# A change to a kernel

A Trainium2 kernel in raw Bass for eight cores. Each change is traced through the code before it is run; then its result is given, and at the end why.

## The inputs

From the reference program:

~~~python
kernel_name = 'mk_macaron_d1_jaxref_1024_4c98e2'
~~~

The reference program's inputs, by name, type and shape, before any split over the cores:

~~~text
L0_attn_x: float32 [8, 2048, 1024]
L0_attn_W_qkv: float32 [1024, 3072]
L0_attn_b_qkv: float32 [3072]
L0_attn_A_qkv: float32 [1024, 8]
L0_attn_B_qkv: float32 [8, 3072]
L0_attn_W_proj: float32 [1024, 1024]
L0_attn_b_proj: float32 [1024]
L0_attn_A_proj: float32 [1024, 8]
L0_attn_B_proj: float32 [8, 1024]
L0_ffn_cn_w1: float32 [1024, 1024]
L0_ffn_cn_b1: float32 [1024]
L0_ffn_cn_w2: float32 [1024, 512]
L0_ffn_cn_b2: float32 [512]
L0_ffn_cn_w3: float32 [512, 256]
L0_ffn_cn_b3: float32 [256]
L0_ffn_cn_w4: float32 [256, 1]
L0_ffn_cn_b4: float32 [1]
L0_ffn_gc_w1: float32 [1024, 512]
L0_ffn_gc_b1: float32 [512]
L0_ffn_gc_w2: float32 [512, 256]
L0_ffn_gc_b2: float32 [256]
L0_ffn_gc_w3: float32 [256, 1]
L0_ffn_gc_b3: float32 [1]
L0_ffn_adaptive_range: float32 [1]
~~~

## The kernel

This version passes the check below. Parts that the changes do not touch are left out, as marked.

~~~python
import numpy as np
import concourse.bass as bass
import concourse.mybir as mybir
from concourse.bass_utils import run_bass_kernel_spmd
F32 = mybir.dt.float32
BF16 = mybir.dt.bfloat16
I32 = mybir.dt.int32
AF = mybir.ActivationFunctionType
ALU = mybir.AluOpType
AX = mybir.AxisListType
SBUF_BASE = 16512
SBUF_END = 229376
N_CORES = 8
T = 2048
D = 1024
CH = 8
TL = 128
NT = 16
SL = 256
NSL = 8
QBL = 512
NQB = 4
KT = 16
H = 16
NPP = NQB * CH
TABLE_LN_EXP = 6
TABLE_GELU = 10
COL_B1, COL_A1, COL_GT, COL_T0, COL_GB3, COL_B4 = range(6)
RSQRT_SEED = 1597463007.0
class Sems:
    def __init__(self, nc):
        self.nc = nc
        self.by_name = {}
    def __call__(self, name):
        if name not in self.by_name:
            self.by_name[name] = self.nc.alloc_semaphore(name)
        return self.by_name[name]
def uv(s, *ps):
    return [("uv", s, p) for p in ps] if s < NSL else []
LAST = (NSL - 1, 2)
def net(s, c, fill=((), (), ())):
    return [("l2", s, c), *fill[0], ("l3", s, c), *fill[1], ("l4", s, c), *fill[2]]
def mid_order():
    yield from mid_head()
    for half in range(2):
        for b in (0, 1):
            for i in range(half, 8, 2):
                yield "mv", b, i
                if half and b and i == 3:
                    yield "low", 2
                if half and b and i in (1, 5):
                    yield ("selk" if i == 1 else "selq"), 0
    for b in (2, 3):
        for p in range(CH):
            yield "mk", b, p
            if b == 2 and p in (2, 6):
                yield ("selk" if p == 2 else "selq"), 1
        for p in range(CH):
            yield "mq", b, p
            if p == 3:
                yield "selk", b
        for i in range(8):
            yield "mv", b, i
            if b == 2 and i == 4:
                yield "low", 3
            if i == 3:
                yield "selq", b
def mid_head():
    for b in (0, 1):
        yield "low", b
        for p in range(CH):
            yield "mk", b, p
    for b in (0, 1):
        for p in range(CH):
            yield "mq", b, p
OUT = {x: i for i, x in enumerate(x for x in mid_order() if x[0] in ("mk", "mq", "mv"))}
TAIL = {8: (1, 1, 1, 1, 2, 2, 2, 2, 2), 9: (1, 1, 2, 2, 3, 13), 10: (1, 1, 1)}
LATE = 2
HEAD = list(mid_order())[:sum(sum(gaps) for gaps in TAIL.values())]
FIRST = sum(x[0] in ("mk", "mq", "mv") for x in HEAD)
BANK = {j: 512 * (j % 4) if j < FIRST else (0, 512, 1024, 1536, 3072)[(j - FIRST) % 5] for j in range(24 * NQB)}
BEHIND = {j: max((i for i in range(j) if BANK[i] == BANK[j]), default=-1) for j in BANK}
def tail_fill(t):
    n = sum(sum(TAIL[u]) for u in TAIL if u < t)
    for k in TAIL[t]:
        yield HEAD[n:n + k]
        n += k
def tensor_turn(f, t):
# ... lines 89 to 97 left out
    if f == "f1" and t in TAIL:
        gaps = list(tail_fill(t))
        for i, (s, c) in enumerate(nets):
            yield from net(s, c, gaps[3 * i:3 * i + 3])
        return
# ... lines 103 to 236 left out
def sync_turn(f, t):
    if 0 <= t - 3 < NSL and (t - 3, 2) != LAST:
        yield from [("h", t - 3, 2, 0), ("h", t - 3, 2, 1)]
    if t < NSL:
        yield "h", t, 0, 0
    if 0 <= t - 1 < NSL:
        yield from [("h", t - 1, 1, 0), ("h", t - 1, 1, 1)]
    if t < NSL:
        yield "h", t, 0, 1
    if f == "f1" and 0 <= t - 4 < NSL:
        yield from [("n2x", 2 * t - 8), ("n2x", 2 * t - 7)]
# ... lines 248 to 260 left out
def places(steps):
    return {x: i for i, x in enumerate(steps)}
ST = ("f1", "f2")
NET = {f: places(x[1:] for x in tensor_order(f) if x[0] == "l2") for f in ST}
ZED = {f: places(x[1:] for x in vector_order(f) if x[0] == "z") for f in ST}
IN_PLACE = (NSL - 2, 2)
IN_ZT = {f: [x for x in ZED[f] if x != IN_PLACE] for f in ST}
BEFORE = {f: {b: a for a, b in zip(IN_ZT[f], IN_ZT[f][1:])} for f in ST}
USE = {f: places((x[1], x[2] - 1) if x[0] == "z" else (x[1], 2) for x in vector_order(f) if x[0] in ("z", "out")) for f in ST}
GEL = {f: [{x[1:3]: n + 1 for n, x in enumerate(x for x in scalar_order(f) if x[0] == "g" and x[3] == i)}
           for i in range(2)] for f in ST}
NETS = {f: list(NET[f]) for f in ST}
def build_program():
    nc = bass.Bass("TRN2", target_bir_lowering=False)
    sem = Sems(nc)
    def din(name, shape):
        return nc.dram_tensor(name, list(shape), F32, kind="ExternalInput").ap()
# ... lines 278 to 284 left out
    BBq = din("BBq", [128, D])
    Wpj = din("Wpj", [128, CH * D])
    ApT = din("ApT", [8, D])
    Bpj = din("Bpj", [8, D])
    cw1 = din("cw1", [2, 8, 128, 512])
    cw2 = din("cw2", [8, 128, 512])
    cw3 = din("cw3", [2, 128, 512])
    gw1 = din("gw1", [8, 128, 512])
    gw2 = din("gw2", [2, 128, 512])
    y = nc.dram_tensor("y", [NT, 2, 128, 512], F32, kind="ExternalOutput").ap()
    x1d = nc.dram_tensor("x1d", [NT, 2, 128, 512], F32, kind="Internal").ap()
    x2d = nc.dram_tensor("x2d", [NT, 2, 128, 512], F32, kind="Internal").ap()
    def rows(dram):
        return dram.rearrange("b p f -> p b f")
    def cut(sb):
        return sb.rearrange("p (b f) -> p b f", f=512)
    def at(name, shape, dtype, off):
        size = int(np.prod(shape[1:])) * mybir.dt.size(dtype)
        assert SBUF_BASE + off + size <= SBUF_END, (name, off, size)
        return nc.alloc_sbuf_tensor_at(name, list(shape), dtype, offset=SBUF_BASE + off)
    class Region:
        def __init__(self, start, end):
            self.off, self.end = start, end
        def new(self, name, shape, dtype):
            t = at(name, shape, dtype, self.off)
            self.off += (int(np.prod(shape[1:])) * mybir.dt.size(dtype) + 31) // 32 * 32
            assert self.off <= self.end, name
            return t
    KB1 = 1024
    rc = Region(0, 3392)
    cols = rc.new("cols", [128, 8], F32)
    cpool = rc.new("cpool", [128, 8], F32)
    ones_c = rc.new("ones_c", [128, 64], BF16)
    selq = rc.new("selq", [128, 128], BF16)
    biasP = rc.new("biasP", [128, H // 2], F32)
    sq32 = rc.new("sq32", [32, 32], F32)
    sq32b = rc.new("sq32b", [32, 32], F32)
    bmax = rc.new("bmax", [16, 8], F32)
    pk = rc.new("pk", [128, 19], F32)
    w4b = rc.new("w4b", [128, 2], BF16)
    gw3rep = rc.new("gw3rep", [128, 2 * 128], BF16)
    gcs = rc.new("gcs", [128, NT * CH], F32)
    gcsum = rc.new("gcsum", [128, CH], F32)
    gcbf = rc.new("gcbf", [128, CH], BF16)
    hg1 = rc.new("hg1bf", [128, 4], BF16)
# ... lines 330 to 355 left out
    b2s, b3s, gb1s, gb2s, w4c, gw3c, ar, b4, gb3 = [
        pk[:, lo:hi] for lo, hi in ((0, 4), (4, 6), (6, 10), (10, 12), (12, 14), (14, 16), (16, 17), (17, 18), (18, 19))]
    def kb(name, shape, dtype, off):
        return at(name, shape, dtype, 3392 + int((off - 4) * KB1))
    XT = kb("XT", [128, NQB * CH * QBL], BF16, 4)
    WO = {"f1": (36, 44), "f2": (106, 114)}
    wcn1 = {f: [kb(f + "wcn1_%d" % h, [128, 4 * D], BF16, WO[f][h]) for h in range(2)] for f in ST}
    wneg = {f: kb(f + "wneg", [128, 4 * D], BF16, 52) for f in ST}
    wcn2 = kb("wcn2", [128, CH * 512], BF16, 60)
# ... lines 365 to 367 left out
    UVO = {"f1": (74, 90, 106, 122), "f2": (138, 154, 74, 170)}
    UV = {f: [kb(f + "uv%d" % i, [128, 4 * D], F32, UVO[f][i]) for i in range(4)] for f in ST}
    ZO = {"f1": 138, "f2": 186}
    zt = {f: [kb(f + "zt%d" % i, [128, D], F32, ZO[f] + 4 * i) for i in range(2)] for f in ST}
    HO = {"f1": 146, "f2": 122}
    hb = {f: [kb(f + "hb%d" % i, [128, D], BF16, HO[f] + 2 * i) for i in range(4)] for f in ST}
    HTO = {"f1": 154, "f2": 36}
    hT = {f: [kb(f + "hT%d" % i, [128, CH * SL], BF16, HTO[f] + 4 * i) for i in range(4)] for f in ST}
    XLO = {"f1": (170, 174, 178, 182), "f2": (194, 198, 90, 94)}
    xl = {f: [kb(f + "xl%d" % i, [128, D], F32, XLO[f][i]) for i in range(4)] for f in ST}
    OTO = {"f1": 186, "f2": 98}
# ... lines 379 to 383 left out
    GWO = {"f1": (122, 130), "f2": (170, 178)}
# ... lines 385 to 390 left out
    NXP = len(xnp)
# ... lines 392 to 396 left out
    KB = [kb("K%d" % b, [128, CH * QBL], BF16, o) for b, o in enumerate((36, 44, 170, 186))]
    QB = [kb("Q%d" % b, [128, CH * QBL], BF16, o) for b, o in enumerate((106, 114, 178, 194))]
    vals = kb("vals", [128, KT * D], BF16, 138)
    tq = [kb("tq%d" % i, [128, QBL], BF16, 52 + i) for i in range(2)]
    sqs = [kb("sqs0", [128, 4 * QBL], BF16, 122), kb("sqs1", [128, 4 * QBL], BF16, 70)]
    Ball = kb("Ball", [128, D], BF16, 206)
    ones_f = kb("ones_f", [1, 128], F32, 126)
    wpf = kb("wpf", [128, CH * D], F32, 4)
    Wp = kb("Wp", [128, CH * D], BF16, 74)
    PT = [kb("PT%d" % i, [128, 2 * QBL], BF16, 122 + 2 * i) for i in range(4)]
    rec = [kb("rec%d" % i, [128, QBL], F32, 202 + 2 * i) for i in range(2)]
    ApT_sb = kb("ApT_sb", [8, D], BF16, 70)
    Bp_sb = kb("Bp_sb", [8, D], BF16, 72)
    BP = kb("BP", [128, D], F32, 130)
    xr = [kb("xr%d" % i, [128, D], F32, o) for i, o in enumerate((90, 94, 102, 44, 48))]
    xn3 = [kb("xn3_%d" % i, [128, D], BF16, 98 + 2 * i) for i in range(2)]
    PS = nc.alloc_psum_tensor("PS", [128, 4096], F32)
    consts = (1e-5, 0.125, 2.0, 0.5, 1.0 / D, -0.5)
    for i, cv in enumerate(consts):
        nc.const_aps.register(F32, cv, cpool[:, i:i + 1])
    def col(i):
        return cols[:, i:i + 1]
    def w1_at(kc, m):
        return (m // 2) * 2048 + kc * 256 + (m % 2) * 128
    def xt_tile(t):
        b, o = t // 4, (t % 4) * TL
        return XT[:, b * 4096:(b + 1) * 4096].rearrange("p (c t) -> p c t", c=CH)[:, :, o:o + TL]
    def xt_chunk(t, kc):
        o = (t // 4) * 4096 + kc * QBL + (t % 4) * TL
        return XT[:, o:o + TL]
    def pairs(buf, s):
        return buf[:, 2 * s:2 * s + 2]
    def one(buf, t):
        return buf[:, t:t + 1]
    LNO = {"f1": 1, "n2": 2, "f2": 3}
    NTP = 6
    LOADS_B1 = {"f1": 1, "f2": 2}
    def wait_xt(eng, t, stage):
        if stage == "f1" and t < NTP:
            eng.wait_ge(sem("xe"), t + 1)
        else:
            eng.wait_ge(sem("xT%d" % t), 16 * (LNO[stage] - (t < NTP)))
    def load_global_weights(eng, f):
        eng.dma_start(cut(wgc1[f][:]), rows(gw1)).then_inc(sem(f + "gw"), 16)
        eng.dma_start(cut(wgc2[f][:]), rows(gw2)).then_inc(sem(f + "gw"), 16)
    FFN_GW = 16 * 2
    L2B = (2048, 2560)
    L3B, STB = 3072, 3584
    GCB = STB + 128
    L4B = L3B
    TPB = (2048, 1024)
    HPB = 2048
    def v_weights(f, kc, h):
        j = (kc + 4) % 8
        if 2 <= j < 6:
            return wneg[f][:, h * 2048 + (j - 2) * 512:h * 2048 + (j - 1) * 512]
        return wcn1[f][h][:, j * 512:(j + 1) * 512]
    def pe_ffn(pe, f):
        for what, *of in tensor_order(f):
            if what == "tp":
# ... lines 457 to 462 left out
                for c in range(CH):
                    o = TPB[t == 1] + c * TL
                    mm = pe.matmul(PS[0:128, o:o + TL], xnp[t % NXP][:, c * 128:(c + 1) * 128], ident[:],
                                   start=True, stop=True)
                mm.then_inc(sem("tp"), 1)
            elif what == "gs":
# ... lines 469 to 472 left out
                else:
                    pe.wait_ge(sem("f2ap"), t + 1)
                    if t == 11:
                        pe.wait_ge(sem("t_norm"), NPP)
                    pe_gs(pe, xn3[t % 2], STB + t * CH)
            elif what == "proj":
                gi, = of
                if gi == 24:
                    pe.wait_ge(sem("t_norm"), NPP)
                if gi >= 26:
                    pe.wait_ge(sem("p_ev"), gi - 1)
                pe_proj(pe, gi, L2B[gi % 2])
            elif what == "uv":
                s, p = of
                q, h = divmod(p, 2)
                i, w = q % 2, q // 2
                o = 1024 * (q % 2) + 512 * h
                if s == 0 and q == 0:
                    pe.wait_ge(sem(f + "w1_%d" % h), 16)
                    if f == "f2" and h == 0:
                        pe.wait_ge(sem("t_exp"), NPP * KT)
                if s == 0 and w == 1:
                    pe.wait_ge(sem(f + "neg"), h + 1)
                if h == 0 and w == 0:
                    wait_xt(pe, 2 * s + i, f)
                    if s:
                        pe.wait_ge(sem(f + "ve"), 2 * s - 1 + i)
                if h == 0 and w == 1:
                    pe.wait_ge(sem(f + "ue"), 2 * s + i + 1)
                for kc in range(CH):
                    rhs = v_weights(f, kc, h) if w else wcn1[f][h][:, kc * 512:(kc + 1) * 512]
                    mm = pe.matmul(PS[0:128, o:o + 512], xt_chunk(2 * s + i, kc), rhs,
                                   start=(kc == 0), stop=(kc == CH - 1))
                if h == 1:
                    mm.then_inc(sem(f + "uv"), 1)
            elif what == "warm":
# ... lines 509 to 511 left out
                for _ in range(n):
                    pe.matmul(PS[0:128, o:o + 512], wcn2[:, 0:128], wcn2[:, 0:512], start=True, stop=True)
            elif what == "th":
                i, = of
# ... lines 516 to 519 left out
                for c in range(CH):
                    o = HPB + D * i + c * TL
                    mm = pe.matmul(PS[0:128, o:o + TL], hb[f][2 * (k % 2) + i][:, c * 128:(c + 1) * 128], ident[:],
                                   start=True, stop=True)
                mm.then_inc(sem("hp"), 1)
            elif what == "l2":
                s, c = of
                k = NET[f][s, c]
                if k == 0:
# ... lines 529 to 531 left out
                    else:
                        pe.wait_ge(sem("p_ev"), NPP)
                if (s, c) == LAST:
                    pe.wait_ge(sem("he"), 2 * ST.index(f) + 2)
                for i in range(2):
                    if (s, c) != LAST:
# ... lines 538 to 591 left out
    def pe_gs(pe, src, o):
        for c in range(CH):
            mm = pe.matmul(PS[0:128, o + c:o + c + 1], src[:, c * 128:(c + 1) * 128], ones_c[:, 0:1],
                           start=True, stop=True)
        mm.then_inc(sem("gs"), 1)
    def act_ffn(act, f):
        if f == "f1":
            act.wait_ge(sem("pk"), 16)
        load_table(act, TABLE_GELU)
        for what, *of in scalar_order(f):
# ... lines 602 to 609 left out
            elif what == "he":
                i, = of
                k = NET[f][LAST]
                act.wait_ge(sem("hp"), 2 * ST.index(f) + i + 1)
                act.wait_ge(sem(f + "l2"), 2 * (k - 3))
                out = hT[f][k % 4][:].rearrange("p (c t) -> p c t", c=CH)[:, :, i * TL:(i + 1) * TL]
# ... lines 616 to 620 left out
                act.wait_ge(sem("kc"), s - NSL + 3)
# ... lines 622 to 712 left out
    def dve_stats(dve, src, mean_var, t):
        st = st6[t % 2]
        for h in range(2):
            dve.bn_stats(st[:, 6 * h:6 * h + 6], src[:, 512 * h:512 * h + 512])
        dve.drain()
        dve.bn_aggr(mean_var[:, 2 * t:2 * t + 2], st[:, 0:12])
# ... lines 719 to 748 left out
    def dve_coupling(dve, f, k, out):
        dve.wait_ge(sem(f + "th"), k + 1)
        dve.drain()
        return dve.tensor_scalar(out, th[:, 2 * (k % 4):2 * (k % 4) + 2], col(COL_B1), col(COL_A1), ALU.mult, ALU.add)
    TWIST = ((0, 512, kB, kP), (256, 768, kN, kM), (512, 0, kN, kM), (768, 256, kB, kP))
    def dve_ffn(dve, f):
        if f == "f1":
            dve.wait_ge(sem("pk"), 16)
            dve.tensor_scalar_mul(col(COL_B4), b4, 0.5)
            dve.tensor_scalar_mul(col(COL_GB3), gb3, 0.5)
# ... lines 759 to 762 left out
        for what, *of in vector_order(f):
# ... lines 764 to 810 left out
            elif what == "z":
# ... lines 812 to 815 left out
                U = [UV[f][s % 4][:, i * D:(i + 1) * D] for i in range(2)]
                V = [UV[f][s % 4][:, (2 + i) * D:(3 + i) * D] for i in range(2)]
# ... lines 818 to 826 left out
                for i in range(2):
# ... lines 828 to 833 left out
                    if c == 1:
                        dve.scalar_tensor_tensor(z[:], V[i], b, U[i], ALU.mult, ALU.add).then_inc(done, 1)
                    elif (s, c) == LAST:
                        dve.scalar_tensor_tensor(z[:], V[i], one(c1, i), z[:], ALU.mult, ALU.add).then_inc(done, 1)
                    elif (s, c) == IN_PLACE:
                        dve.tensor_scalar_mul(V[i], V[i], b)
                        dve.drain()
                        dve.scalar_tensor_tensor(V[i], U[i], one(als, i), V[i], ALU.mult, ALU.add)
                        dve.drain()
                        dve.scalar_tensor_tensor(V[i], B1[f][:], one(g1, i), V[i], ALU.mult, ALU.add).then_inc(done, 1)
                    else:
                        dve.tensor_scalar_mul(z[:], B1[f][:], one(g1, i))
# ... lines 846 to 850 left out
            elif what == "w":
                s, = of
                bes = pairs(be, s % 4)
                for i in range(2):
                    U, V = [UV[f][s % 4][:, n * D:(n + 1) * D] for n in (i, 2 + i)]
                    dve.drain()
                    dve.tensor_tensor(U, B1[f][:], U, ALU.subtract)
                    dve.drain()
                    dve.scalar_tensor_tensor(V, U, one(bes, i), V, ALU.mult, ALU.add)
            elif what == "out":
                s, = of
# ... lines 862 to 870 left out
                dve.drain()
                dve.tensor_tensor(bes, bes, q1[:], ALU.add)
                dve.tensor_tensor(als, als, q2[:], ALU.subtract)
                dve.drain()
# ... lines 875 to 878 left out
                dve.tensor_scalar_mul(kN[:], kB[:], -1.0)
                dve.tensor_tensor(q1[:], kH[:], kB[:], ALU.add)
                dve.tensor_tensor(q2[:], kH[:], kB[:], ALU.subtract)
                dve.drain()
# ... lines 883 to 885 left out
                    last.then_inc(sem("kc"), 1)
                for i in range(2):
# ... lines 888 to 895 left out
                    for to, of_, b, m in () if by_act else TWIST:
                        dve.tensor_scalar(o[:, to:to + 256], x[:, of_:of_ + 256], one(b, i), one(m, i), ALU.mult, ALU.add)
                    dve.drain()
                    dve.scalar_tensor_tensor(x[:], x[:], one(kA, i), o[:], ALU.mult, ALU.add).then_inc(sem(f + "out"), 1)
            else:
                s, = of
# ... lines 902 to 905 left out
    def dve_neg(dve, f, q):
        dve.wait_ge(sem(f + "w1_%d" % q), 16)
        dve.tensor_scalar_mul(wneg[f][:, q * 2048:(q + 1) * 2048], wcn1[f][q][:, 1024:3072], -1.0
                              ).then_inc(sem(f + "neg"), 1)
    def sp_ffn(sp, f):
        for what, *of in sync_order(f):
            if what == "xt":
                t, = of
                sp.wait_ge(sem("f1ap"), t + 1)
                sp.dma_start_transpose(xt_tile(t), xnp[t % NXP][:]).then_inc(sem("xT%d" % t), 16)
            elif what == "x2":
                t, = of
                sp_x2(sp, t)
            elif what == "h":
                s, c, i = of
                k = NET[f][s, c]
                sp.wait_ge(sem(f + "h%d" % i), GEL[f][i][s, c])
                if k >= 4:
                    sp.wait_ge(sem(f + "l2"), 2 * (k - 3))
                if k in (2, 3) and f == "f1":
                    for t in (2 * k + 2, 2 * k + 3):
                        wait_xt(sp, t, "f1")
                    sp.wait_ge(sem("gs"), 2 * k + 4)
                if k == 0 and f == "f2":
                    sp.wait_ge(sem("t_st"), NPP * KT)
                if k in (2, 3) and f == "f2":
                    sp.wait_ge(sem("x2st%d" % (k - 2)), 16 * 8)
                out = hT[f][k % 4][:].rearrange("p (c t) -> p c t", c=CH)[:, :, i * TL:(i + 1) * TL]
                sp.dma_start_transpose(out, hb[f][2 * (k % 2) + i][:]).then_inc(sem(f + "hT%d%d" % (k % 4, i)), 16)
            else:
                t, = of
                sp.wait_ge(sem("n2ap"), t + 1)
                sp.dma_start_transpose(xt_tile(t), xn[t % 3][:]).then_inc(sem("xT%d" % t), 16)
    def load_x(pool, f, t):
# ... lines 940 to 947 left out
        if f == "f2":
            if t == 0:
                pool.wait_ge(sem("f2g_pe"), 3)
                pool.wait_ge(sem("p_mm"), 24)
            pool.wait_ge(sem("x2st%d" % (t % 2)), 16 * (8 if t in (2, 3) else t // 2 + 1))
        pool.dma_start(cut(xl[f][t % 4][:]), rows(src[t])).then_inc(sem(f + "xl%d" % (t % 4)), 16)
    def store_x(pool, f, t):
        dst = x1d if f == "f1" else y
        pool.wait_ge(sem(f + "out"), t + 1)
        pool.dma_start(rows(dst[t]), cut(xl[f][t % 4][:])).then_inc(sem(f + "st%d" % (t % 4)), 16)
    LOWB, KSB, QSB = 3584, 2048, 2560
    BD_PROD, BD_NORM, BD_ROW, BD_BC, BD_BIAS = range(1, 6)
    def group(p):
        return 32 * (p % 4)
    def wv_at(half, kc):
        buf, k = (Wv1, kc) if half else (Wv0[kc // 6], kc % 6)
        return buf[:, k * 512:(k + 1) * 512]
    def pe_close(pe, last):
# ... lines 966 to 971 left out
        for j in js:
            what, b, p = list(OUT)[j]
            g, o = group(p), BANK[j]
            pe.wait_ge(sem("low_ev"), b + 1)
            if what == "mv":
                kt = p // 2
                mm = pe.matmul(PS[0:128, o:o + 512], tq[b % 2][g:g + 9, kt * 128:(kt + 1) * 128], Ball[g:g + 9, 512:1024],
                               start=False, stop=True, tile_position=(g, 0))
            else:
                c = (0 if what == "mk" else 256) + 128 * (p // 4)
                mm = pe.matmul(PS[0:128, o:o + QBL], Ball[g:g + 9, c:c + 128], tq[b % 2][g:g + 9, :],
                               start=False, stop=True, tile_position=(g, 0))
            mm.then_inc(sem("o_mm"), 1)
    def pe_mid(pe, what, b, *of):
# ... lines 986 to 1040 left out
    def pe_bound(pe):
        pe.wait_ge(sem("bound"), BD_ROW)
        pe.matmul(PS[0:128, LOWB:LOWB + H // 2], ones_f[:], sq32b[0:1, 16:16 + H // 2], start=True, stop=True
                  ).then_inc(sem("bound"), 1)
    def act_mid(act, what, b, *of):
# ... lines 1046 to 1052 left out
        elif what in ("mk", "mq", "mv"):
# ... lines 1054 to 1068 left out
            if what == "mv":
                kt, half = 4 * b + p // 2, p % 2
                to = vals[:, kt * D + half * 512:kt * D + (half + 1) * 512]
            else:
                to = (KB if what == "mk" else QB)[b][:, p * QBL:(p + 1) * QBL]
            act.activation(to, PS[0:128, BANK[j]:BANK[j] + 512], AF.Copy).then_inc(sem("ev"), 1)
            if what == "mv" and b == 0 and p == 1:
# ... lines 1076 to 1081 left out
    def dve_squares(dve, b, w):
        what, src = ("mq", QB[b]) if w else ("mk", KB[b])
        for h in range(2):
            i = 4 * b + 2 * w + h
            dve.wait_ge(sem("ev"), OUT[what, b, 4 * h + 3] + 1)
            if i >= 2:
                dve.wait_ge(sem("sel"), i - 1)
            part = src[:, h * 4 * QBL:(h + 1) * 4 * QBL]
            dve.tensor_tensor(sqs[h][:], part, part, ALU.mult).then_inc(sem("sqd"), 1)
    def dve_bmax(dve, b, w):
        bank = QSB if w else KSB
        dve.wait_ge(sem("sel"), 4 * b + 2 * w + 2)
        dve.reduce_max(bmax[0:16, 4 * w + b:4 * w + b + 1], PS[0:16, bank:bank + QBL], axis=AX.X
                       ).then_inc(sem("bmx"), 1)
    def dve_mid(dve):
# ... lines 1097 to 1107 left out
        dve.wait_ge(sem("bound"), BD_NORM)
        dve.tensor_scalar(sq32[0:16, 0:1], sq32[0:16, 7:8], -1.05 / 8.0, -0.125, ALU.mult, ALU.add)
        dve.drain()
        dve.transpose(sq32b[0:32, 0:32], sq32[0:32, 0:32])
        dve.drain()
        heads = sq32b[0:1, 0:H].rearrange("p (h two) -> p h two", two=2)
        dve.tensor_tensor(sq32b[0:1, 16:16 + H // 2], heads[:, :, 0], heads[:, :, 1], ALU.min
                          ).then_inc(sem("bound"), 1)
        dve.wait_ge(sem("bound"), BD_BC)
        dve.tensor_copy(biasP[:], PS[0:128, LOWB:LOWB + H // 2]).then_inc(sem("bound"), 1)
    TASK = 10
    PARTS = {8: (0, 1, 2, 3), 12: (4, 5, 6, 7)}
    PARTS_LAST = {4: (0, 1, 2, 3), 8: (4, 5, 6, 7)}
    def slot(t):
        return t % 3 if t < 14 else t - 11
    def parts(pp):
        return PARTS_LAST if pp == NPP - 1 else PARTS
    def pv_bank(pp):
        return 2048 + 1024 * (pp % 2)
    def free_bank(pp):
        return pv_bank(pp + 1)
    def gs_of(pp):
        return (pp - 11) // 2 if pp >= 11 and pp % 2 == 1 else None
    def pe_merge(pe, kc):
        for half in range(2):
            o = free_bank(kc) + 512 * half
            pe.wait_ge(sem("ap"), 32)
            pe.matmul(PS[0:128, o:o + 512], ApT_sb[0:8, kc * 128:(kc + 1) * 128],
                      Bp_sb[0:8, half * 512:(half + 1) * 512], start=True, stop=True).then_inc(sem("wb_mm"), 1)
    def dve_merge(dve, kc):
        dve.wait_ge(sem("wpf%d" % (kc // 2)), 16)
        for half in range(2):
            o = free_bank(kc) + 512 * half
            to = kc * D + half * 512
            dve.wait_ge(sem("wb_mm"), 2 * kc + half + 1)
            dve.scalar_tensor_tensor(Wp[:, to:to + 512], PS[0:128, o:o + 512], 2.0, wpf[:, to:to + 512],
                                     ALU.mult, ALU.add).then_inc(sem("wb"), 1)
    def pe_proj(pe, gi, o, parts=range(CH)):
        t, half = divmod(gi, 2)
        qb, tt = divmod(t, 4)
        for kc in parts:
            mm = pe.matmul(PS[0:128, o:o + 512], QB[qb][:, kc * QBL + tt * TL:kc * QBL + (tt + 1) * TL],
                           Wp[:, kc * D + half * 512:kc * D + (half + 1) * 512], start=(kc == 0), stop=(kc == CH - 1))
        if kc == CH - 1:
            mm.then_inc(sem("p_mm"), 1)
    def dve_proj(dve, gi, o):
        t, half = divmod(gi, 2)
        x = xr[slot(t)]
        part = x[:, half * 512:(half + 1) * 512]
        if half == 0:
            dve.wait_ge(sem("xb"), t + 1)
        dve.wait_ge(sem("p_mm"), gi + 1)
        dve.drain()
        dve.tensor_tensor(part, PS[0:128, o:o + 512], part, ALU.add).then_inc(sem("p_ev"), 1)
        if half == 1:
            dve.drain()
            dve_stats(dve, x, mv, t)
        if half == 1 and t < 12:
            dve_rstd1(dve, mv, rs, t)
            if t >= 2:
                dve.wait_ge(sem("gs"), NT + t - 1)
                wait_xt(dve, t - 2, "f2")
            dve.drain()
            dve.tensor_scalar(xn3[t % 2][:], x[:], mv[:, 2 * t:2 * t + 1], one(rs, t), ALU.subtract, ALU.mult
                              ).then_inc(sem("f2ap"), 1)
    def pe_attn(pe):
        pe.wait_ge(sem("ev"), 24 * NQB)
        pe.wait_ge(sem("bound"), BD_BIAS)
        for g in range(NPP * KT + 2):
            if g >= 2:
                pe.wait_ge(sem("t_exp"), g - 1)
            if g < NPP * KT:
                pp, kt = divmod(g, KT)
                qb, p = divmod(pp, CH)
                s0 = 1024 * (g % 2)
                for h in range(2):
                    ko = p * QBL + (kt % 4) * 128
                    mm = pe.matmul(PS[0:128, s0 + 512 * h:s0 + 512 * h + QBL],
                                   KB[kt // 4][64 * h:64 * h + 64, ko:ko + 128],
                                   QB[qb][64 * h:64 * h + 64, p * QBL:(p + 1) * QBL],
                                   start=True, stop=True, tile_position=(64 * h, 0))
                mm.then_inc(sem("t_st"), 1)
            if g < 2:
                continue
            pp, kt = divmod(g - 2, KT)
            p = pp % CH
            if kt == 0:
                if pp >= 2:
                    pe.wait_ge(sem("t_norm"), pp - 1)
                if 1 <= pp <= 8:
                    pe.wait_ge(sem("wb"), 2 * pp)
                if pp and gs_of(pp - 1) is not None:
                    pe.wait_ge(sem("gcv"), gs_of(pp - 1) + 1)
            o = pv_bank(pp)
            for h in range(2):
                v = kt * D + (2 * p + h) * 64
                pe.matmul(PS[64 * h:64 * h + 64, o:o + QBL], vals[:, v:v + 64],
                          PT[(g - 2) % 4][:, h * QBL:(h + 1) * QBL], start=(kt == 0), stop=(kt == KT - 1),
                          tile_position=(0, 64 * h))
            if kt == 1 and pp >= 9:
                pe.wait_ge(sem("p_ev"), pp - 8)
            if kt % 2 == 1:
                for i in range(4):
                    h = i % 2
                    mm = pe.matmul(PS[32 * i:32 * i + 32, o + 512:o + 512 + QBL], ones_c[:, 0:32],
                                   PT[(g - 3 + i // 2) % 4][:, h * QBL:(h + 1) * QBL],
                                   start=(kt == 1), stop=(kt == KT - 1), tile_position=(0, 32 * i))
            if kt == KT - 1:
                mm.then_inc(sem("t_pv"), 1)
            if kt == TASK and pp:
                pe.wait_ge(sem("t_norm"), pp)
            if kt == TASK and pp < CH:
                pe_merge(pe, pp)
            if kt == TASK and gs_of(pp) is not None:
                pe.wait_ge(sem("f2ap"), gs_of(pp) + 1)
                pe_gs(pe, xn3[gs_of(pp) % 2], free_bank(pp))
            if pp >= CH and kt in parts(pp):
                pe.wait_ge(sem("t_sum"), pp)
                if pp == CH:
                    pe.wait_ge(sem("wb"), 2 * CH)
                pe_proj(pe, pp - CH, free_bank(pp) + 512, parts(pp)[kt])
    def act_attn(act):
        act.wait_ge(sem("bound"), BD_BIAS)
        for g in range(NPP * KT):
            pp = g // KT
            p = pp % CH
            s0 = 1024 * (g % 2)
            act.wait_ge(sem("t_st"), g + 1)
            act.activation(PT[g % 4][:], PS[0:128, s0:s0 + 1024], AF.Exp, bias=biasP[:, p:p + 1], scale=0.125
                           ).then_inc(sem("t_exp"), 1)
    def dve_norm(dve, pp):
        qb, p = divmod(pp, CH)
        o, r = pv_bank(pp), rec[pp % 2]
        dve.wait_ge(sem("t_pv"), pp + 1)
        dve.tensor_copy(r[0:64], PS[64:128, o + 512:o + 512 + QBL])
        dve.drain()
        dve.tensor_tensor(r[0:64], r[0:64], PS[0:64, o + 512:o + 512 + QBL], ALU.add).then_inc(sem("t_sum"), 1)
        dve.drain()
        dve.reciprocal(r[0:64], r[0:64])
        dve.drain()
        for i in range(4):
            h = i // 2
            last = dve.tensor_tensor(QB[qb][32 * i:32 * i + 32, p * QBL:(p + 1) * QBL], PS[32 * i:32 * i + 32, o:o + QBL],
                                     r[32 * h:32 * h + 32], ALU.mult)
        last.then_inc(sem("t_norm"), 1)
    def dve_attn(dve):
        for pp in range(NPP):
            if pp:
                dve_norm(dve, pp - 1)
            if pp < CH:
                dve_merge(dve, pp)
            else:
                if gs_of(pp) is not None:
                    t, o = gs_of(pp), free_bank(pp)
                    dve.wait_ge(sem("gs"), NT + t + 1)
                    dve.tensor_copy(gcs[:, t * CH:(t + 1) * CH], PS[0:128, o:o + CH]).then_inc(sem("gcv"), 1)
                dve_proj(dve, pp - CH, free_bank(pp) + 512)
            if pp in (20, 27):
                dve_neg(dve, "f2", (pp - 20) // 7)
        dve_norm(dve, NPP - 1)
    def load_x1(sp, t):
        if t < 3:
            sp.wait_ge(sem("wb"), 2 * CH)
        elif t < 14:
            sp.wait_ge(sem("x2st%d" % ((t - 3) % 2)), 16 * ((t - 3) // 2 + 1))
        else:
            sp.wait_ge(sem("t_st"), (NPP - 1) * KT + 8)
        sp.wait_ge(sem("f1st%d" % (t % 4)), 16 * (t // 4 + 1))
        sp.dma_start(cut(xr[slot(t)][:]), rows(x1d[t])).then_inc(sem("xr%d" % slot(t)), 16)
    def sp_x2(sp, t):
        sp.wait_ge(sem("f2ap"), t + 1)
        sp.dma_start_transpose(xt_tile(t), xn3[t % 2][:]).then_inc(sem("xT%d" % t), 16)
        sp.dma_start(rows(x2d[t]), cut(xr[slot(t)][:])).then_inc(sem("x2st%d" % (t % 2)), 16)
    def pool_bias(pool, t):
        pool.wait_ge(sem("xr%d" % slot(t)), 16 * (t // 3 + 1 if t < 14 else 1))
        if t == 0:
            pool.wait_ge(sem("f2B1"), 32)
        pool.tensor_tensor(xr[slot(t)][:], xr[slot(t)][:], BP[:], ALU.add).then_inc(sem("xb"), 1)
    def load_xp(pool, t):
        if t >= 8:
            pool.wait_ge(sem("f1ap"), t - 7)
        pool.dma_start(cut(xlp[t % 8][:]), rows(xs[t])).then_inc(sem("xp%d" % (t % 8)), 16)
    def load_qk(pool, dst, q0, q, when):
        pool.wait_ge(sem("f1l2"), 2 * (NET["f1"][when] + 1))
        pool.dma_start(cut(dst[:, q * 2048:(q + 1) * 2048]), rows(Wqk[q0 + q])).then_inc(sem("wqk_%d" % q), 16)
    def load_table(act, i):
        act.add_instruction(mybir.InstLoadActFuncSet(
            name=nc.get_next_instruction_name(), act_func_set_id=i, ins=[], outs=[]))
    with nc.Block() as block:
        @block.sync
        def _(sp):
            sp.dma_start(cut(xlp[0][:]), rows(xs[0])).then_inc(sem("xq0"), 16)
            sp.dma_start(cut(xlp[1][:]), rows(xs[1])).then_inc(sem("xq1"), 16)
            sp.dma_start(pk[:], pack).then_inc(sem("pk"), 16)
            sp_ffn(sp, "f1")
            sp.wait_ge(sem("o_mm"), 24 * NQB)
            for q in range(4):
                sp.dma_start(wpf[:, q * 2048:(q + 1) * 2048], Wpj[:, q * 2048:(q + 1) * 2048]).then_inc(sem("wpf%d" % q), 16)
            sp.dma_start(cut(BP[:]), rows(bpr)).then_inc(sem("f2B1"), 16)
            sp.dma_start(cut(B1["f2"][:]), rows(b1r)).then_inc(sem("f2B1"), 16)
            for t in range(3):
                load_x1(sp, t)
            for t in range(12):
                if t == 11:
                    load_x1(sp, 14)
                    load_x1(sp, 15)
                sp_x2(sp, t)
# ... lines 1315 to 1318 left out
        def _(pool):
            for h in range(2):
                pool.dma_start(cut(wcn1["f1"][h][:]), rows(cw1[h])).then_inc(sem("f1w1_%d" % h), 16)
            pool.wait_ge(sem("consts"), 1)
            pool.affine_select(ident[:], ident[:], pattern=[[-1, 128]], compare_op=ALU.is_equal, fill=0.0, base=0,
                               channel_multiplier=1).then_inc(sem("ident"), 1)
            pool.dma_start(cut(B1["f1"][:]), rows(b1r)).then_inc(sem("f1B1"), 16)
            for t in range(2, 6):
                load_xp(pool, t)
            pool.dma_start(cut(wcn2[:]), rows(cw2)).then_inc(sem("w23"), 16)
            pool.dma_start(cut(wcn3[:]), rows(cw3)).then_inc(sem("w23"), 16)
            load_xp(pool, 6)
            load_xp(pool, 7)
# ... lines 1332 to 1338 left out
            for s in range(NSL):
# ... lines 1340 to 1346 left out
                if s == 5:
# ... lines 1348 to 1354 left out
                    for part, lo in zip(Wv0, (0, 6)):
                        pool.dma_start(cut(part[:]), rows(Wva[0, lo:lo + (6, 2)[lo // 6]])).then_inc(sem("wv"), 16)
                if s == 6:
                    pool.wait_ge(sem("f1z"), 2 * (ZED["f1"][7, 2] + 1))
                    pool.wait_ge(sem("wv"), 32)
                    pool.dma_start(cut(Wv1[:]), rows(Wva[1])).then_inc(sem("wv"), 16)
                for t in (2 * s, 2 * s + 1):
                    store_x(pool, "f1", t)
                    if t + 4 < NT:
                        load_x(pool, "f1", t + 4)
            pool.wait_ge(sem("sel"), 4 * NQB)
            pool.dma_start(ApT_sb[:], ApT).then_inc(sem("ap"), 16)
            pool.dma_start(Bp_sb[:], Bpj).then_inc(sem("ap"), 16)
            for h in range(2):
                for t in range(5 * h, 5 * h + 5):
                    pool_bias(pool, t)
                pool.wait_ge(sem("p_mm"), 8 * (h + 1))
                pool.dma_start(cut(wcn1["f2"][h][:]), rows(cw1[h])).then_inc(sem("f2w1_%d" % h), 16)
            for t in range(10, NT):
                pool_bias(pool, t)
            pool.wait_ge(sem("t_st"), NPP * KT)
            pool.wait_ge(sem("p_mm"), 24)
            load_global_weights(pool, "f2")
            for t in range(4):
                load_x(pool, "f2", t)
            for t in range(NT):
                store_x(pool, "f2", t)
                if t + 4 < NT:
                    load_x(pool, "f2", t + 4)
            for n in range(4):
                pool.wait_ge(sem("f2st%d" % n), 16 * 4)
        @block.vector
        def _(dve):
            for i, cv in enumerate(consts):
                dve.memset(cpool[:, i:i + 1], cv)
            dve.memset(ones_c[:], 1.0)
            dve.memset(ident[:], 1.0)
            dve.memset(sq32[:], 0.0)
# ... lines 1393 to 1406 left out
        def _(act):
            act.wait_ge(sem("consts"), 1)
            act_ffn(act, "f1")
            act_attn(act)
            act_ffn(act, "f2")
        @block.tensor
        def _(pe):
            pe.wait_ge(sem("consts"), 1)
            pe_ffn(pe, "f1")
            pe_bound(pe)
            pe_attn(pe)
            pe_ffn(pe, "f2")
    return nc
_CACHE = {}
def _get_program():
    if not _CACHE:
        _CACHE["nc"] = build_program()
    return _CACHE["nc"]
def kernel(**inputs):
    def of(name):
        return np.asarray(inputs["L0_" + name], dtype=np.float32)
    def by_rows(w):
        return w.reshape(-1, 128, w.shape[1]).transpose(1, 0, 2).reshape(128, -1)
    def by_parts(w, n):
        return np.stack([by_rows(part) for part in np.split(w, n, axis=1)])
    def columns(v):
        return v.reshape(-1, 128).T
    def rows(v):
        return np.repeat(v[None], 128, axis=0)
    def blocks(a):
        return a.reshape(a.shape[:-1] + (-1, 512)).swapaxes(-3, -2)
    def low_rank(Bm, bias):
        rows9 = np.concatenate([Bm, bias[None]])
        q, k, v = (rows9[:, i * D:(i + 1) * D] for i in range(3))
        out = np.zeros((128, D), np.float32)
        for g in range(4):
            at = [w[:, 128 * p:128 * (p + 1)] for w in (k, q) for p in (g, g + 4)] + [v[:, 512 * (g % 2):512 * (g % 2 + 1)]]
            out[32 * g:32 * g + 9] = np.concatenate(at, axis=1)
        return out
# ... lines 1446 to 1470 left out
~~~

## The check

Each version is built for the chip and then run in the instruction-level simulator with its race detector on. The run must end, and the outputs must be finite and agree with the reference within bounds. A version can fail by a data race, a semaphore race, a deadlock, NaN or inf, wrong values, a read of memory that it has not written, or a refusal by the build. The simulator fills memory that was never written with NaN and refuses most reads of bytes that still belong to an earlier tile. The race detector takes semaphore waits and drains, with what follows from them, as order. Queue order serves between TensorE's matmuls and transposes, except in the row-tile case below; on another engine it does not order a compute instruction's write after an earlier compute instruction's read, whatever the distance. It also counts as data races, when nothing orders them, two engines on one PSUM bank and 32-partition quadrant, reads included; two matmuls from different row tiles of one tiling mode into one bank and quadrant; and two Pool instructions in which different Q7 cores both read or both write the same 16 partitions, the cores being counted from each operand's start partition. A wait on an engine's compute instruction covers its earlier compute instructions. Most reads of SBUF or PSUM bytes last written under another tensor's name are refused, padding included.

## Change 1, to the kernel above

~~~diff
--- before.py
+++ after.py
@@ -38,6 +38,11 @@
 def uv(s, *ps):
     return [("uv", s, p) for p in ps] if s < NSL else []
 LAST = (NSL - 1, 2)
+POWS = {0: 4, 4: 8, 8: 12, 12: 16, 16: 20, 20: 24, 24: 28}
+LOG2E = 1.4426950408889634
+WPF = ("xq0", "xq1", "pk", "wpf")
+EXPS = [(pp, kt) for pp in range(NPP) for kt in range(KT) if not (kt == KT - 1 and pp in POWS.values())]
+NA = len(EXPS)
 def net(s, c, fill=((), (), ())):
     return [("l2", s, c), *fill[0], ("l3", s, c), *fill[1], ("l4", s, c), *fill[2]]
 def mid_order():
@@ -317,6 +322,7 @@
     ones_c = rc.new("ones_c", [128, 64], BF16)
     selq = rc.new("selq", [128, 128], BF16)
     biasP = rc.new("biasP", [128, H // 2], F32)
+    bias2 = rc.new("bias2", [128, H // 2], F32)
     sq32 = rc.new("sq32", [32, 32], F32)
     sq32b = rc.new("sq32b", [32, 32], F32)
     bmax = rc.new("bmax", [16, 8], F32)
@@ -407,6 +413,8 @@
     rec = [kb("rec%d" % i, [128, QBL], F32, 202 + 2 * i) for i in range(2)]
     ApT_sb = kb("ApT_sb", [8, D], BF16, 70)
     Bp_sb = kb("Bp_sb", [8, D], BF16, 72)
+    PG = kb("PG", [128, 2 * QBL], BF16, 206)
+    pg_in = [kb("pg_in%d" % i, [128, 2 * QBL], F32, o) for i, o in enumerate((56, 70))]
     BP = kb("BP", [128, D], F32, 130)
     xr = [kb("xr%d" % i, [128, D], F32, o) for i, o in enumerate((90, 94, 102, 44, 48))]
     xn3 = [kb("xn3_%d" % i, [128, D], BF16, 98 + 2 * i) for i in range(2)]
@@ -490,7 +498,7 @@
                 if s == 0 and q == 0:
                     pe.wait_ge(sem(f + "w1_%d" % h), 16)
                     if f == "f2" and h == 0:
-                        pe.wait_ge(sem("t_exp"), NPP * KT)
+                        pe.wait_ge(sem("t_exp"), NA)
                 if s == 0 and w == 1:
                     pe.wait_ge(sem(f + "neg"), h + 1)
                 if h == 0 and w == 0:
@@ -927,7 +935,7 @@
                         wait_xt(sp, t, "f1")
                     sp.wait_ge(sem("gs"), 2 * k + 4)
                 if k == 0 and f == "f2":
-                    sp.wait_ge(sem("t_st"), NPP * KT)
+                    sp.wait_ge(sem("t_st"), NA)
                 if k in (2, 3) and f == "f2":
                     sp.wait_ge(sem("x2st%d" % (k - 2)), 16 * 8)
                 out = hT[f][k % 4][:].rearrange("p (c t) -> p c t", c=CH)[:, :, i * TL:(i + 1) * TL]
@@ -1115,13 +1123,17 @@
                           ).then_inc(sem("bound"), 1)
         dve.wait_ge(sem("bound"), BD_BC)
         dve.tensor_copy(biasP[:], PS[0:128, LOWB:LOWB + H // 2]).then_inc(sem("bound"), 1)
+        dve.drain()
+        dve.tensor_scalar_mul(bias2[:], biasP[:], LOG2E)
     TASK = 10
     PARTS = {8: (0, 1, 2, 3), 12: (4, 5, 6, 7)}
+    PARTS_POW = {5: (0, 1, 2, 3), 9: (4, 5, 6, 7)}
+    POW_AT = 13
     PARTS_LAST = {4: (0, 1, 2, 3), 8: (4, 5, 6, 7)}
     def slot(t):
         return t % 3 if t < 14 else t - 11
     def parts(pp):
-        return PARTS_LAST if pp == NPP - 1 else PARTS
+        return PARTS_LAST if pp == NPP - 1 else PARTS_POW if pp in POWS else PARTS
     def pv_bank(pp):
         return 2048 + 1024 * (pp % 2)
     def free_bank(pp):
@@ -1135,7 +1147,7 @@
             pe.matmul(PS[0:128, o:o + 512], ApT_sb[0:8, kc * 128:(kc + 1) * 128],
                       Bp_sb[0:8, half * 512:(half + 1) * 512], start=True, stop=True).then_inc(sem("wb_mm"), 1)
     def dve_merge(dve, kc):
-        dve.wait_ge(sem("wpf%d" % (kc // 2)), 16)
+        dve.wait_ge(sem(WPF[kc // 2]), 16 if kc // 2 == 3 else 32)
         for half in range(2):
             o = free_bank(kc) + 512 * half
             to = kc * D + half * 512
@@ -1170,27 +1182,40 @@
             dve.drain()
             dve.tensor_scalar(xn3[t % 2][:], x[:], mv[:, 2 * t:2 * t + 1], one(rs, t), ALU.subtract, ALU.mult
                               ).then_inc(sem("f2ap"), 1)
+    def pe_score(pe, pp, kt, banks):
+        qb, p = divmod(pp, CH)
+        ko = p * QBL + (kt % 4) * 128
+        for h in range(2):
+            mm = pe.matmul(PS[0:128, banks + 512 * h:banks + 512 * h + QBL], KB[kt // 4][64 * h:64 * h + 64, ko:ko + 128],
+                           QB[qb][64 * h:64 * h + 64, p * QBL:(p + 1) * QBL],
+                           start=True, stop=True, tile_position=(64 * h, 0))
+        return mm
+    def pe_values(pe, pp, kt, probs, before):
+        p, o = pp % CH, pv_bank(pp)
+        for h in range(2):
+            v = kt * D + (2 * p + h) * 64
+            pe.matmul(PS[64 * h:64 * h + 64, o:o + QBL], vals[:, v:v + 64], probs[:, h * QBL:(h + 1) * QBL],
+                      start=(kt == 0), stop=(kt == KT - 1), tile_position=(0, 64 * h))
+        if kt == 1 and pp >= 9:
+            pe.wait_ge(sem("p_ev"), pp - 8)
+        if kt % 2 == 1:
+            for i in range(4):
+                mm = pe.matmul(PS[32 * i:32 * i + 32, o + 512:o + 512 + QBL], ones_c[:, 0:32],
+                               (before, probs)[i // 2][:, (i % 2) * QBL:(i % 2 + 1) * QBL],
+                               start=(kt == 1), stop=(kt == KT - 1), tile_position=(0, 32 * i))
+        if kt == KT - 1:
+            mm.then_inc(sem("t_pv"), 1)
     def pe_attn(pe):
         pe.wait_ge(sem("ev"), 24 * NQB)
         pe.wait_ge(sem("bound"), BD_BIAS)
-        for g in range(NPP * KT + 2):
+        for g in range(NA + 2):
             if g >= 2:
                 pe.wait_ge(sem("t_exp"), g - 1)
-            if g < NPP * KT:
-                pp, kt = divmod(g, KT)
-                qb, p = divmod(pp, CH)
-                s0 = 1024 * (g % 2)
-                for h in range(2):
-                    ko = p * QBL + (kt % 4) * 128
-                    mm = pe.matmul(PS[0:128, s0 + 512 * h:s0 + 512 * h + QBL],
-                                   KB[kt // 4][64 * h:64 * h + 64, ko:ko + 128],
-                                   QB[qb][64 * h:64 * h + 64, p * QBL:(p + 1) * QBL],
-                                   start=True, stop=True, tile_position=(64 * h, 0))
-                mm.then_inc(sem("t_st"), 1)
+            if g < NA:
+                pe_score(pe, *EXPS[g], 1024 * (g % 2)).then_inc(sem("t_st"), 1)
             if g < 2:
                 continue
-            pp, kt = divmod(g - 2, KT)
-            p = pp % CH
+            pp, kt = EXPS[g - 2]
             if kt == 0:
                 if pp >= 2:
                     pe.wait_ge(sem("t_norm"), pp - 1)
@@ -1198,22 +1223,12 @@
                     pe.wait_ge(sem("wb"), 2 * pp)
                 if pp and gs_of(pp - 1) is not None:
                     pe.wait_ge(sem("gcv"), gs_of(pp - 1) + 1)
-            o = pv_bank(pp)
-            for h in range(2):
-                v = kt * D + (2 * p + h) * 64
-                pe.matmul(PS[64 * h:64 * h + 64, o:o + QBL], vals[:, v:v + 64],
-                          PT[(g - 2) % 4][:, h * QBL:(h + 1) * QBL], start=(kt == 0), stop=(kt == KT - 1),
-                          tile_position=(0, 64 * h))
-            if kt == 1 and pp >= 9:
-                pe.wait_ge(sem("p_ev"), pp - 8)
-            if kt % 2 == 1:
-                for i in range(4):
-                    h = i % 2
-                    mm = pe.matmul(PS[32 * i:32 * i + 32, o + 512:o + 512 + QBL], ones_c[:, 0:32],
-                                   PT[(g - 3 + i // 2) % 4][:, h * QBL:(h + 1) * QBL],
-                                   start=(kt == 1), stop=(kt == KT - 1), tile_position=(0, 32 * i))
-            if kt == KT - 1:
-                mm.then_inc(sem("t_pv"), 1)
+                if pp - 1 in POWS:
+                    pe.wait_ge(sem("w_in"), list(POWS).index(pp - 1) + 1)
+            pe_values(pe, pp, kt, PT[(g - 2) % 4], PT[(g - 3) % 4])
+            if kt == KT - 2 and pp in POWS.values():
+                pe.wait_ge(sem("w_pow"), list(POWS.values()).index(pp) + 1)
+                pe_values(pe, pp, KT - 1, PG, PT[(g - 2) % 4])
             if kt == TASK and pp:
                 pe.wait_ge(sem("t_norm"), pp)
             if kt == TASK and pp < CH:
@@ -1226,10 +1241,29 @@
                 if pp == CH:
                     pe.wait_ge(sem("wb"), 2 * CH)
                 pe_proj(pe, pp - CH, free_bank(pp) + 512, parts(pp)[kt])
+            if kt == POW_AT and pp in POWS:
+                if pp < CH:
+                    pe.wait_ge(sem("wb"), 2 * pp + 2)
+                else:
+                    pe.wait_ge(sem("p_ev"), pp - 7)
+                pe_score(pe, POWS[pp], KT - 1, free_bank(pp)).then_inc(sem("w_st"), 1)
+    def dve_pow(dve, pp):
+        i, o, p = list(POWS).index(pp), free_bank(pp), POWS[pp] % CH
+        if i:
+            dve.wait_ge(sem("w_pow"), i)
+        dve.wait_ge(sem("w_st"), i + 1)
+        dve.tensor_scalar(pg_in[pp >= CH][:], PS[0:128, o:o + 1024], 0.125 * LOG2E, bias2[:, p:p + 1], ALU.mult, ALU.add
+                          ).then_inc(sem("w_in"), 1)
+    def pool_pow(pool, pp):
+        i = list(POWS).index(pp)
+        if i:
+            pool.wait_ge(sem("t_pv"), list(POWS.values())[i - 1] + 1)
+        pool.wait_ge(sem("w_in"), i + 1)
+        pool.tensor_tensor(PG[:], cpool[:, 2:3].to_broadcast([128, 2 * QBL]), pg_in[pp >= CH][:], ALU.pow
+                           ).then_inc(sem("w_pow"), 1)
     def act_attn(act):
         act.wait_ge(sem("bound"), BD_BIAS)
-        for g in range(NPP * KT):
-            pp = g // KT
+        for g, (pp, kt) in enumerate(EXPS):
             p = pp % CH
             s0 = 1024 * (g % 2)
             act.wait_ge(sem("t_st"), g + 1)
@@ -1262,6 +1296,8 @@
                     dve.wait_ge(sem("gs"), NT + t + 1)
                     dve.tensor_copy(gcs[:, t * CH:(t + 1) * CH], PS[0:128, o:o + CH]).then_inc(sem("gcv"), 1)
                 dve_proj(dve, pp - CH, free_bank(pp) + 512)
+            if pp in POWS:
+                dve_pow(dve, pp)
             if pp in (20, 27):
                 dve_neg(dve, "f2", (pp - 20) // 7)
         dve_norm(dve, NPP - 1)
@@ -1271,7 +1307,7 @@
         elif t < 14:
             sp.wait_ge(sem("x2st%d" % ((t - 3) % 2)), 16 * ((t - 3) // 2 + 1))
         else:
-            sp.wait_ge(sem("t_st"), (NPP - 1) * KT + 8)
+            sp.wait_ge(sem("t_st"), EXPS.index((NPP - 1, 7)) + 1)
         sp.wait_ge(sem("f1st%d" % (t % 4)), 16 * (t // 4 + 1))
         sp.dma_start(cut(xr[slot(t)][:]), rows(x1d[t])).then_inc(sem("xr%d" % slot(t)), 16)
     def sp_x2(sp, t):
@@ -1302,7 +1338,7 @@
             sp_ffn(sp, "f1")
             sp.wait_ge(sem("o_mm"), 24 * NQB)
             for q in range(4):
-                sp.dma_start(wpf[:, q * 2048:(q + 1) * 2048], Wpj[:, q * 2048:(q + 1) * 2048]).then_inc(sem("wpf%d" % q), 16)
+                sp.dma_start(wpf[:, q * 2048:(q + 1) * 2048], Wpj[:, q * 2048:(q + 1) * 2048]).then_inc(sem(WPF[q]), 16)
             sp.dma_start(cut(BP[:]), rows(bpr)).then_inc(sem("f2B1"), 16)
             sp.dma_start(cut(B1["f2"][:]), rows(b1r)).then_inc(sem("f2B1"), 16)
             for t in range(3):
@@ -1365,14 +1401,21 @@
             pool.wait_ge(sem("sel"), 4 * NQB)
             pool.dma_start(ApT_sb[:], ApT).then_inc(sem("ap"), 16)
             pool.dma_start(Bp_sb[:], Bpj).then_inc(sem("ap"), 16)
-            for h in range(2):
-                for t in range(5 * h, 5 * h + 5):
-                    pool_bias(pool, t)
-                pool.wait_ge(sem("p_mm"), 8 * (h + 1))
-                pool.dma_start(cut(wcn1["f2"][h][:]), rows(cw1[h])).then_inc(sem("f2w1_%d" % h), 16)
-            for t in range(10, NT):
+            for pp in range(NPP):
+                if pp in (16, 24):
+                    h = (pp - 16) // 8
+                    pool.wait_ge(sem("p_mm"), 8 * (h + 1))
+                    pool.dma_start(cut(wcn1["f2"][h][:]), rows(cw1[h])).then_inc(sem("f2w1_%d" % h), 16)
+                if pp == CH:
+                    pool_bias(pool, 0)
+                    pool_bias(pool, 1)
+                if pp >= CH and pp % 2 == 0:
+                    pool_bias(pool, pp // 2 - 2)
+                if pp in POWS:
+                    pool_pow(pool, pp)
+            for t in range(14, NT):
                 pool_bias(pool, t)
-            pool.wait_ge(sem("t_st"), NPP * KT)
+            pool.wait_ge(sem("t_st"), NA)
             pool.wait_ge(sem("p_mm"), 24)
             load_global_weights(pool, "f2")
             for t in range(4):
~~~

### Trace

**1. Inventory of the diff, in order.**
- Constants: `POWS` maps seven source passes to target passes 4..28. `EXPS` drops kt=15 of each target, so `NA = 512 - 7 = 505`. `WPF` names four semaphores.
- `bias2`: a [128, 8] F32 tile in the constants region.
- `PG` at kb 206 (2 KiB bf16) and `pg_in0/1` at kb 56 and 70 (4 KiB F32 each).
- `t_exp` and `t_st` totals become `NA` in `pe_ffn`, `sp_ffn` and pool.
- `dve_mid`: drain, then `bias2 = biasP * LOG2E`.
- `PARTS_POW = {5: ..., 9: ...}`, `POW_AT = 13`, and `parts(pp)`.
- `dve_merge` waits on `WPF`; SP increments it.
- `pe_score` and `pe_values` are factored out; `pe_attn` gains waits on `w_in` and `w_pow`, and a score into `free_bank(pp)`.
- New `dve_pow`, `pool_pow`; `act_attn` walks `EXPS`.
- `dve_attn` calls `dve_pow`; `load_x1` uses an `EXPS` index.
- The pool loop over biases and weight loads becomes a loop over pp.

**2. Space.** `PG` ends at 16512 + 3392 + 204·1024 = 228800, below 229376. The constants region grows by 32 bytes; its printed entries total 2048 of 3392 with `bias2`, and some entries are left out.

**3. Does the new exponent indexing keep pairs of probabilities aligned?** Trip g=2 handles (0,0). At an odd kt in `EXPS`, kt-1 is the previous entry, so `PT[(g - 3) % 4]` is right. For a target pass, kt=14 is followed by `pe_values(pe, pp, KT - 1, PG, PT[(g - 2) % 4])`, where `before` is kt=14. `t_pv` still rises once per pass. Slot g%4 was last read in trip g-1, before score g was issued, and ACT waits `t_st >= g + 1`. This holds, and the last trip, g=506, handles entry 504 = (31,15).

**4. Who writes `bias2` before `dve_pow(0)` reads it as a scalar?** The Trainium skill's page "VectorE: DVE Perf Modes" warns that a same-engine read after write needs a semaphore or a drain. No drain stands between them in the printed lines. However, PE waits `wb >= 2` before the score; DVE raises `wb` after writing `bias2`, and `dve_pow` waits `w_st >= 1`. The loop through PE orders the pair.

**5. Do `pg_in` and `PG` overlap live data?** `pg_in0` covers kb 56..60 and serves pp 0 and 4. The second half of `wneg["f2"]` also lies there, written at pp 27. By then `dve_pow(8)` has waited `w_pow >= 2`, so Pool's last read is over. `pg_in1` covers 70..74, where `ApT_sb` and `Bp_sb` lie; their last matmuls precede the `w_st` score of pp 8 on PE. `PG` takes `Ball`'s bytes; those matmuls precede `ev >= 96`. Rewriting `pg_in` waits `w_pow >= i`, and rewriting `PG` waits `t_pv` of the previous target plus 1. Each buffer is fully written before its read.

**6. Is the Pool operand legal?** `pool_pow` reads SBUF only, with base 2.0 from `cpool[:, 2:3]`, which is `consts[2]`, and Pool has waited on `consts`. All operands start at partition 0. The Trainium skill does not say whether `ALU.pow` is available on this engine, so this stays a small unknown. The value 2^(log2e·(0.125s + bias)) equals the exponential.

**7. Are the reused semaphores safe?** `xq0`, `xq1` and `pk` stand at 16 from the startup loads. The second increments come after `o_mm >= 96`, and `dve_merge` waits 32 (16 for `wpf`). The printed early waits on `pk` are long past.

**8. Are the score banks free at kt=13?** For pp 0 and 4 the merge writes both banks at kt=10, and PE waits `wb >= 2*pp + 2`. For pp ≥ 8 PE waits `p_ev >= pp - 7`, which evacuates the projection of that pass. `gs_of(pp)` is None for even pp. Before the next pass starts in that bank, `w_in` is waited. No bank conflict shows here.

**9. Can the queues wait in a circle?** Pool at pp=16 waits `p_mm >= 8`, met in pass 15; the power of pass 16 is needed only in pass 20. At pp=24 it waits `p_mm >= 16`, met in pass 23. `pool_bias(3)` at pp=10 needs `x2st0`, whose `f2ap` comes at DVE pass 9, and is used at pass 14. No circle appears.

**10. What does moving the projection parts alter?** The old `PARTS` placed chunks 4..7 at kt=12, after this line at kt=10:

`if kt == TASK and pp: pe.wait_ge(sem("t_norm"), pp)`

The new `PARTS_POW` places them at kt=9, before it. The projection reads `QB[qb][:, kc * QBL + ...]`, which `dve_norm` rewrites in place. At pp=8, gi=0, so t=0 and qb=0: chunk 7 of `QB[0]` is needed, and `dve_norm(dve, 7)` writes it, raising `t_norm` to 8.

Which waits has PE passed by pp=8, kt=9? At kt=0 it waited `t_norm >= 7` and `wb >= 16`; at kt=5 and 9, `t_sum >= 8`.

**11. Does one of these cover the write?** `t_sum` 8 is raised by the add into `r[0:64]`. The reciprocal and the four multiplies into `QB` follow it, with only the last raising `t_norm`. A wait on a compute instruction covers the engine's earlier compute instructions, not later ones. `wb` 16 comes from `dve_merge(7)`, which DVE runs before `dve_norm(7)`. The `p_ev` wait at kt=1 needs pp ≥ 9. The `t_exp` waits concern ACT, and ACT takes nothing from DVE's norm. So nothing orders the matmul read of chunk 7 after the DVE write.

**12. Is it only pp=8?** At pp=12, gi=4 lies in block 0, normalized long ago. At pp=16, gi=8, t=4, qb=1: chunk 7 is written by `dve_norm(15)`, which raises `t_norm` to 16. PE holds `t_norm >= 15`, `t_sum >= 16` and `p_ev >= 8`, the last from DVE's pass 15, before that norm. The gap repeats, and again at pp=24 with qb=2. `PARTS_LAST` at pp=31 uses gi=23 in block 2, finished at norm 23.

**13. Weighing.** The unordered read of `QB` chunk 7 in pass 8 exists on every schedule as a missing order, even where DVE usually finishes in time, so a race detector should report it. The availability of `pow` on Pool is the only rival, and nothing printed decides against it. The forecast is a data race between PE's projection at kt=9 and DVE's normalization.

Verdict before the run: it fails with a data race (chance of passing: 4 in 100).

### Result

The version failed with a data race.

~~~text
RaceCondition: Single-core race (core 0)
READ(Q0_167) without proper synchronization with prior op WRITE(Q0_167) which is DVE instruction #752, but this READ is only synchronized with DVE instructions through #750.
Prior Instruction I-2343 : DVE TensorTensor out=[dt.bfloat16@Q0_167_set+3584:[[4096, 32], [1, 512]]] in=[dt.float32@PS_set+3072:[[4096, 32], [1, 512]], dt.float32@rec1_185_set:[[512, 32], [1, 512]]] op=AluOpType.mult 
Current Instruction I-10666 :  PE Matmult out=[dt.float32@PS_set+3584:[[4096, 128], [1, 512]]] in=[dt.bfloat16@Wp_179_set+7168:[[8192, 128], [1, 512]], dt.bfloat16@Q0_167_set+3584:[[4096, 128], [1, 128]]] start_tensor_calc=False stop_tensor_calc=True tile_size=(128, 128) tile_position=(0, 0)  update:S[p_mm]++1
~~~

## Trying a fix

Steps 10 to 12 found this fault. Q0 offset 3584 is chunk 7, written by `dve_norm(7)` as DVE #752; `t_sum` orders PE only through #750. PE I-10666, stopping at kt=9 through `PARTS_POW`, precedes the `t_norm` wait at `TASK`. Moving it to 10 mends passes 8, 16 and 24.

~~~diff
--- before.py
+++ after.py
@@ -1128,5 +1128,5 @@
     TASK = 10
     PARTS = {8: (0, 1, 2, 3), 12: (4, 5, 6, 7)}
-    PARTS_POW = {5: (0, 1, 2, 3), 9: (4, 5, 6, 7)}
+    PARTS_POW = {5: (0, 1, 2, 3), TASK: (4, 5, 6, 7)}
     POW_AT = 13
     PARTS_LAST = {4: (0, 1, 2, 3), 8: (4, 5, 6, 7)}
~~~

In trip kt=10 the wait `t_norm >= pp` stands before `pe_proj`, so chunk 7 is read after its normalization; chunks 0..3 at kt=5 are older. The projection still ends before the score at kt=13, which waits `p_ev`. No count or space changes. The remaining risk is a fault that the first one hid from pass 8 on: `pg_in1`, the later Pool powers, or the numbers. No such fault shows in the printed lines. Chance of passing: 87 in 100.

The patched version passed the check.

The run confirms the cure by order: `TASK` puts chunks 4..7 behind the `t_norm` wait of the same trip and keeps the rest of the change. What it gives up is one trip of the earlier placement, kt=10 in place of kt=9. Nothing hidden from pass 8 on showed. The message reported pass 8 alone; passes 16 and 24, mended by the same line, rest on the code. The patched version was not run on a chip.

## Why change 1 failed

The deciding rule is in the check's text and the code: a wait on a compute instruction covers the producer's compute instructions up to the one that raised it, not later ones. Before the change, chunks 4..7 stood at kt=12, behind the kt=10 wait for `t_norm`, whose count rises only on the last multiply into `QB`.

A chip lacks the order too: the Trainium skill (architecture page) says engines synchronize only through semaphores and calls unsynchronized access a real hazard. The query values that chunk 7 of `QB[0]` held before `dve_norm(7)` overwrote them could enter the projection; how often was not run.

The trace in hindsight. The forecast before the first run was right, and steps 10 and 11 decided it.

Step 4 misquotes its page: "needs a semaphore or a drain". The VectorE page lists the semaphore, one intervening DVE op, or strict ordering as removing the stale read; the step's closing loop through TensorE stands.

Step 6's open doubt about `ALU.pow` on Pool is settled for the build and simulator by the patched version, which keeps it and passed. Step 7 covers only printed waits.

To carry over. When a change moves a read to an earlier loop trip, list the waits that the reader has passed by that trip, and check that one is raised, directly or through another engine that waited, by the write itself, by a later compute instruction of the same producer or behind its drain, not by an earlier instruction of that producer.
